# A change to a kernel

A Trainium2 kernel in Tile for eight cores. Each change is traced through the code before it is run; then its result is given, and at the end why.

## The inputs

From the reference program:

~~~python
kernel_name = 'mk_conv_preact_d4_conv_nchw16_r4_77368a'
~~~

The reference program's inputs, by name, type and shape, before any split over the cores:

~~~text
x: bfloat16 [8, 16, 128, 128]
L0_conv_w_experts: bfloat16 [3, 16, 16, 3, 3]
L0_conv_bias: bfloat16 [16]
L0_conv_fc_w: bfloat16 [3, 16]
L0_conv_fc_b: bfloat16 [3]
L1_conv_weight: bfloat16 [16, 1, 3, 3]
L3_conv_w1: bfloat16 [64, 128]
L3_conv_w2: bfloat16 [64, 64]
L3_conv_w3: bfloat16 [64, 64]
L3_conv_w4: bfloat16 [64, 64]
L3_conv_w5: bfloat16 [64, 64]
~~~

## The kernel

This version passes the check below.

~~~python
from contextlib import ExitStack
import numpy as np
import concourse.bass as bass
from concourse import mybir
from concourse.libnrt import PhysicalAddress, get_dma_mask_from_physical, logical_to_physical_core_id
from concourse.mybir import AluOpType as A, ActivationFunctionType as F
BF = mybir.dt.bfloat16
F32 = mybir.dt.float32
WP = 132
def input_shard_spec():
    return {"x": (("core_a", "core_b", "hbm"), None, None, None)}
def _bf16(a):
    return np.ascontiguousarray(a.astype(mybir.dt.np(BF)))
def _consts():
    p = np.arange(128)
    j, c = p // 16, p % 16
    same_c = (c[:, None] == c[None, :]).astype(np.float32)
    gm = ((c[:, None] // 2) == (c[None, :] // 2)).astype(np.float32) / 16.0
    dj = j[:, None] - j[None, :]
    ident = np.eye(128, dtype=np.float32)
    pz = np.arange(96)
    tz, cz, gz = pz // 48, (pz % 48) // 3, pz % 3
    ph = np.zeros((128, 96), np.float32)
    ph[cz, pz] = 1.0
    mk = np.zeros((128, 3, 8), np.float32)
    for dy in range(3):
        for jp in range(8):
            mk[:, dy, jp] = (j == jp + dy - 1)
    dc = (c[:, None] == np.arange(16)[None, :]).astype(np.float32)
    mh = np.zeros((128, 128), np.float32)
    mh[pz, np.where(tz == 1, 7, 0) * 16 + cz] = 1.0
    sel = np.zeros((128, 16), np.float32)
    row = np.arange(64)
    sel[row, (row // 32) * 8 + row % 8] = 1.0
    gs = (p[:, None] // 8 == np.arange(16)[None, :]).astype(np.float32)
    biga = np.concatenate([ident, gm, ph, same_c], 1)
    big = np.concatenate([mh, same_c * (dj >= 0), same_c * (dj <= 0), mk.reshape(128, 24), dc, sel, gs], 1)
    rd = np.zeros((16, 8, 128), np.float32)
    rb = np.zeros((16, 8, 128), np.float32)
    rh = np.zeros((16, 6, 96), np.float32)
    for d in range(8):
        rd[c, d, p] = (j == d)
        rb[c, d, p] = np.abs(j - d) <= 1
    for t in range(2):
        for g in range(3):
            rh[cz, 3 * t + g, pz] = (tz == t) & (gz == g)
    small = np.concatenate([rd.reshape(16, -1), rh.reshape(16, -1), rb.reshape(16, -1)], 1)
    h = np.arange(128)
    cnt1 = np.minimum(h + 8, 127) - np.maximum(h - 8, 0) + 1
    hh = 8 * np.arange(16)[None, :] + j[:, None]
    cnt = cnt1[hh][:, :, None] * cnt1[None, None, :] / 289.0 - 1.0
    return dict(biga=_bf16(biga), big=_bf16(big), small=_bf16(small), cnt=_bf16(cnt.reshape(128, 2048)))
def _flat(t):
    return t.rearrange("p a b -> p (a b)")
def _shift3(ap, off, n):
    f = _flat(ap)
    return bass.AP(f.tensor, f.offset + off, [list(f.ap[0]), [1, 3], [1, n]])
def kernel(tc, ins, outs):
    nc = tc.nc
    POOLQ = (3,)
    order = (
        "P00 V000 P40 V001 V400 P50 V401 M00D1 E001 M40D1 P10 V50D E401 P30 V100 V101 M50D1 M10D1 E501 P41 "
        "V30D E101 P01 M30D1 P20 V41A V01D E301 M41D1 P51 M01G1 V20D E411 P11 V51A M20D1 P42 V11D P31 E201 "
        "M51D1 P21 M11G1 V31D V42A P70 E511 M42D1 V21D E421 P52 M31G1 V700 P60 E012 M21D1 V52D P12 V701 V60D "
        "M52G1 E211 P02 V12D E311 P32 V02A M60D2 P43 V32D M12G1 E521 P22 M02D1 E602 P53 V43D P61 V53D M32G1 "
        "V22A P71 V61D E022 P13 M22G1 V71D E321 P03 E432 V13D M61D2 F20 E221 V03D P33 E612 O20 P23 V33D P62 "
        "E032 V23D F00 V62A P72 O00 E232 M62D1 V72D F10 E621 M72D1 P63 O10 E721 P73 V63D V73A E631 F30 E731 "
        "F40 O30 O40 "
    )
    cdata = _consts()
    K = {k: nc.inline_tensor(v, name="k_" + k) for k, v in cdata.items()}
    out = outs[0]
    xi = ins["x"][0]
    V, S, T, G, Q = nc.vector, nc.scalar, nc.tensor, nc.gpsimd, nc.sync
    with (
        tc.sbuf_pool(name="cst", bufs=1) as cp,
        tc.sbuf_pool(name="act", bufs=1) as ap,
        tc.sbuf_pool(name="sm", bufs=1) as sp,
        tc.sbuf_pool(name="mlp", bufs=3) as mp,
        tc.manual_schedule(),
        ExitStack() as late,
        ExitStack() as front,
    ):
        def cst(name, shape, dt=BF):
            return cp.tile(shape, dt, name="c_" + name)
        def small(name, n=1, dt=F32):
            return sp.tile([128, n], dt, name=name)
        XR = ap.tile([128, 16, 128], BF, name="XR")
        X0 = ap.tile([128, 16, WP], BF, name="X0")
        ZS = ap.tile([32, 16, WP], BF, name="ZS")
        ZX = ap.tile([96, 16, WP], BF, name="ZX")
        E0 = cst("e0", [16, 3, 16, 9])
        CA = cst("ca", [128, cdata["biga"].shape[1]])
        C16 = cst("c16", [16, cdata["small"].shape[1]])
        CB = cst("cb", [128, cdata["big"].shape[1]])
        SW = cst("sw", [16, 13])
        fcb = cst("fcb", [128, 3])
        w1n = cst("w1n", [64, 128])
        WN = [cst(f"wn{l}", [64, 2, 64]) for l in (2, 3, 4)]
        w5n = cst("w5n", [64, 2, 64])
        CNT = cst("cnt", [128, 16, 128])
        Q.dma_start(out=XR[:], in_=xi.rearrange("c (r j) w -> j c r w", j=8))
        w_e = ins["L0_conv_w_experts"]
        Q.dma_start(out=E0[:], in_=w_e[:, :, :, :, :].rearrange("n o c a b -> c n o (a b)"))
        Q.dma_start(out=C16[:], in_=K["small"][:, :])
        Q.dma_start(out=CA[:], in_=K["biga"][:, :])
        warm = small("warm", 2)
        V.memset(warm[:], 0.0)
        S.activation(warm[:, 0:1], warm[:, 1:2], F.Exp)
        xr = xi.rearrange("c (r j) w -> c r j w", j=8)
        Q.dma_start(out=CB[:], in_=K["big"][:, :])
        G.dma_start(out=SW[:, 0:3], in_=ins["L0_conv_fc_w"][:, :].rearrange("n c -> c n"))
        G.dma_start(out=SW[:, 3:4], in_=ins["L0_conv_bias"][:, None])
        G.dma_start(out=SW[:, 4:13], in_=ins["L1_conv_weight"][:, :, :, :].rearrange("c one a b -> c (one a b)"))
        G.dma_start(out=fcb[:], in_=ins["L0_conv_fc_b"][None, :].broadcast_to([128, 3]))
        G.dma_start(out=ZS[0:16, 1:16, 2:130], in_=xr[:, 0:15, 7, :])
        G.dma_start(out=ZS[16:32, 0:15, 2:130], in_=xr[:, 1:16, 0, :])
        G.dma_start(out=ZS[0:16, 0:1, 2:130], in_=xi[:, 1:2, :])
        G.dma_start(out=ZS[16:32, 15:16, 2:130], in_=xi[:, 126:127, :])
        Q.dma_start(out=w1n[:], in_=ins["L3_conv_w1"][:, :])
        for wn, l in zip(WN, (2, 3, 4)):
            Q.dma_start(out=wn[:], in_=ins[f"L3_conv_w{l}"][:, :].unsqueeze(1).broadcast_to([64, 2, 64]))
        Q.dma_start(out=w5n[:], in_=ins["L3_conv_w5"][:, :].unsqueeze(1).broadcast_to([64, 2, 64]))
        Q.dma_start(out=CNT[:], in_=K["cnt"][:, :].rearrange("p (r w) -> p r w", r=16))
        def cut(t, pos, n):
            pos[0] += n
            return t[:, pos[0] - n:pos[0]]
        pa_, pb_ = [0], [0]
        ID, gmb, phb, SC = cut(CA, pa_, 128), cut(CA, pa_, 128), cut(CA, pa_, 96), cut(CA, pa_, 128)
        MHL, VP, VN = cut(CB, pb_, 128), cut(CB, pb_, 128), cut(CB, pb_, 128)
        MK = cut(CB, pb_, 24).rearrange("p (a b) -> p a b", a=3)
        DC, SEL, GS = cut(CB, pb_, 16), cut(CB, pb_, 16), cut(CB, pb_, 16)
        VB = (VP, SC, VN)
        RD = C16[:, 0:1024].rearrange("c (d p) -> c d p", d=8)
        RH = C16[:, 1024:1600].rearrange("c (d p) -> c d p", d=6)
        RB = C16[:, 1600:2624].rearrange("c (d p) -> c d p", d=8)
        HZ = cst("hz", [128, 640])
        V.memset(HZ[:], 0.0)
        mhalf = small("mhalf", 2)
        V.memset(mhalf[:, 0:1], -0.5)
        V.memset(mhalf[:, 1:2], 0.5)
        one = small("one")
        V.memset(one[:], 1.0)
        ones = cst("ones", [128, 128], F32)
        V.memset(ones[:], 1.0)
        onec = cst("onec", [128, 1])
        V.memset(onec[:], 1.0)
        EPS = small("EPS", 2)
        V.memset(EPS[:, 0:1], 0.0)
        V.memset(EPS[:, 1:2], 1e-5)
        Y = ap.tile([128, 16, WP], BF, name="Y")
        ZY = ap.tile([96, 16, WP], BF, name="ZY")
        X1 = ap.tile([128, 16, 128], BF, name="X1")
        X2 = ap.tile([128, 18, 144], BF, name="X2")
        H = ap.tile([128, 18, 128], BF, name="H")
        XN = ap.tile([128, 16, WP], BF, name="XN")
        H3 = ap.tile([128, 18, 128], BF, name="H3")
        WH0 = cst("wh0", [96, 8, 16])
        WF = cst("wf", [128, 2, 5, 128], F32)
        WS = cst("ws", [128, 2, 5, 128])
        W5 = cst("w5", [128, 2, 32])
        V.memset(ZS[:, :, 0:2], 0.0)
        V.memset(ZS[:, :, 130:132], 0.0)
        V.memset(WH0[:], 0.0)
        V.memset(Y[:, :, 0:2], 0.0)
        V.memset(Y[:, :, 130:132], 0.0)
        V.memset(ZY[:], 0.0)
        V.memset(X2[:, :, 0:8], 0.0)
        V.memset(X2[:, :, 136:144], 0.0)
        V.memset(X2[:, 0:18:17, 8:136], 0.0)
        V.memset(H[:, 0:18:17, :], 0.0)
        V.memset(XN[:, :, 0:2], 0.0)
        V.memset(XN[:, :, 130:132], 0.0)
        V.memset(WF[:, :, 4, :], 0.0)
        V.memset(W5[:], 0.0)
        W45 = cst("w45", [128, 2, 2, 64])
        V.memset(W45[:], 0.0)
        if True:
            pr = front.enter_context(tc.psum_pool(name="pr", bufs=6))
            pa = front.enter_context(tc.psum_pool(name="pa", bufs=1))
            SMP = pa.tile([128, 512], F32, name="SMP")
            SM, PW = SMP[:, 0:128], SMP[:, 128:512]
            DUM = pa.tile([128, 512], F32, name="DUM")
            def acc_tile():
                return pr.tile([128, 512], F32, name="acc")
            def heat(n, w=384):
                for _ in range(n):
                    T.matmul(DUM[:, 0:w], HZ[:, 0:128], HZ[:, 128:128 + w], start=True, stop=True)
            def rows(q):
                return slice(4 * q, 4 * q + 4)
            def stat_pre(bn, mm, bias=None, both=None):
                V.bn_aggr(mm[:], bn[:].rearrange("p a b -> p (a b)"))
                if both is not None:
                    V.tensor_tensor(mm[:], mm[:], both, A.add)
                if bias is not None:
                    V.tensor_scalar(mm[:, 0:1], mm[:, 0:1], bias, None, A.add)
                V.scalar_tensor_tensor(mm[:, 1:2], mm[:, 0:1], mm[:, 0:1], mm[:, 1:2], A.mult, A.add)
            def variance(ve, ms):
                V.scalar_tensor_tensor(ve[:], ms[:, 0:1], ms[:, 0:1], ms[:, 1:2], A.mult, A.subtract, reverse1=True)
            def stat_post(ps, tag):
                ms, ve = small("ms" + tag, 2), small("ve" + tag)
                V.tensor_tensor(ms[:], ps, EPS[:], A.add)
                variance(ve, ms)
                return ms, ve
            def power(ve, tag, k=0):
                rs = small("rs" + tag)
                G.tensor_tensor(rs[:], ve[:], mhalf[:, k:k + 1], A.pow)
                return rs
            ME = cst("me", [128, 3, 3, 8, 16])
            MH = cst("mh", [96, 3, 2, 16])
            EV = E0[:].rearrange("c n o d -> c n d o")
            pj = [acc_tile() for b in range(4)]
            def expand(jp):
                dys = [dy for dy in range(3) if 0 <= jp + dy - 1 < 8]
                o_ap = pj[jp // 3][:, (jp % 3) * 144:(jp % 3) * 144 + 144]
                for i, dy in enumerate(dys):
                    T.matmul(o_ap, RD[:, jp + dy - 1, :], EV[:, :, dy * 3:dy * 3 + 3, :],
                             start=(i == 0), stop=(i == len(dys) - 1))
            def me_copy(b):
                n = min(3, 8 - 3 * b)
                S.copy(ME[:, :, :, 3 * b:3 * b + n, :].rearrange("p n d j o -> p (n d) j o"),
                       pj[b][:, :144 * n].rearrange("p (j m o) -> p m j o", j=n, o=16))
            def x0_copy(q):
                S.copy(X0[:, rows(q), 2:130], XR[:, rows(q), :])
            bn0 = sp.tile([128, 3, 6], F32, name="bn0")
            for q in range(3):
                V.bn_stats(bn0[:, q, :], _flat(XR[:, 4 * q:min(4 * q + 4, 11), :]))
            SA = small("SA", 2)
            junk5 = mp.tile([128, 5, 128], BF, name="junk5")
            junk = mp.tile([128, 512], BF, name="junk")
            S.activation(X0[:, 11:16, 2:130], XR[:, 11:16, :], F.Copy, accum_out=SA[:, 0:1])
            S.activation(_flat(junk5[:]), _flat(XR[:, 11:16, :]), F.Square, accum_out=SA[:, 1:2])
            GMF = cst("gmf", [128, 224], F32)
            GM, PH = GMF[:, 0:128], GMF[0:16, 128:224]
            GK, GM75 = cst("gk", [128, 128], F32), cst("gm75", [128, 128], F32)
            S.mul(GK[:], CA[:, 128:256], 1.0 / 2048.0)
            S.mul(GM75[:], CA[:, 128:256], 0.6875)
            S.copy(GMF[:], CA[:, 128:352])
            heat(22)
            for jp in range(4):
                expand(jp)
            T.matmul(SM[:, 0:2], GK[:], SA[:], start=True, stop=False)
            mm0, mt = small("mm0", 2), small("mt")
            stat_pre(bn0, mm0)
            T.matmul(SM[:, 0:2], GM75[:], mm0[:], start=False, stop=True)
            for jp in range(4, 6):
                expand(jp)
            T.matmul(pj[3][:, 96:109], SC[0:16, :], SW[:], start=True, stop=True)
            for jp in range(6, 8):
                expand(jp)
            fcs = small("fcs", 6)
            me_copy(0)
            S.mul(fcs[:, 3:6], fcb[:], 1.0 / 128.0)
            S.mul(fcs[:, 0:3], pj[3][:, 96:99], 0.125)
            wrep = small("wrep", 13)
            S.copy(wrep[:], pj[3][:, 96:109])
            me_copy(1)
            ac = [acc_tile() for q in range(5)]
            PART = [(4 * q, 4) for q in range(3)] + [(12, 2), (14, 2)]
            def part(t, q, off=0, w=128):
                r0, n = PART[q]
                return t[:, r0:r0 + n, off:off + w]
            def acc0(q):
                return ac[q][:, 0:128 * PART[q][1]]
            def id0(q):
                T.matmul(acc0(q), ID, part(XR, q), start=True, stop=False)
            id0(0)
            for t in range(2):
                for g in range(3):
                    T.matmul(pj[3][0:96, 48 * t:48 * t + 48], RH[:, 3 * t + g, :], EV[:, :, 6 * t + g, :],
                             start=(g == 0), stop=(g == 2))
            T.matmul(pj[3][:, 128:192], w1n[:], CA[0:64, 0:64], start=True, stop=True)
            me_copy(2)
            G.tensor_copy(X0[:, :, 1:2], XR[:, :, 1:2])
            G.tensor_copy(X0[:, :, 130:131], XR[:, :, 126:127])
            G.tensor_copy(ZS[:, :, 1:2], ZS[:, :, 3:4])
            G.tensor_copy(ZS[:, :, 130:131], ZS[:, :, 128:129])
            Q.dma_start(out=_flat(ZX[:])[:, 1:2111], in_=_shift3(ZS[:], 0, 2110))
            V.tensor_scalar(mt[:], SA[:, 0:1], 1.0 / 2048.0, None, A.mult)
            V.scalar_tensor_tensor(mt[:], mm0[:, 0:1], 0.6875, mt[:], A.mult, A.add)
            V.tensor_copy(X0[:, rows(0), 2:130], XR[:, rows(0), :])
            ms0, ve0 = stat_post(SM[:, 0:2], "0")
            w1T = cst("w1T", [128, 64])
            S.copy(w1T[:], pj[3][:, 128:192])
            S.copy(MH[:].rearrange("p n t o -> p t n o"), pj[3][0:96, 0:96].rearrange("p (t n o) -> p t n o", t=2, n=3))
            rs0 = power(ve0, "0")
            GR = [(0, 1), (2, 3), (4, 5), (6,), (7,)]
            box = [ap.tile([128, 4, 4 * len(g), 128], BF, name=f"box{i}") for i, g in enumerate(GR)]
            own = nc.partition_id(engines=[mybir.EngineType.Pool, mybir.EngineType.SP])
            cc = late.enter_context(tc.collective(replica_groups=[list(range(8))], shared_outs=[b[:] for b in box], sems=10))
            cc.wait_entry_barrier(synchronizes=[])
            pool_ = small("pool_")
            V.tensor_tensor(pool_[:], mt[:], ms0[:, 0:1], A.subtract)
            fp = small("fp", 3)
            V.tensor_scalar(fp[:], fcs[:, 0:3], pool_[:], None, A.mult)
            ex = small("ex", 4)
            V.tensor_copy(ex[:, 3:4], ms0[:, 0:1])
            mb = small("mb", 2, BF)
            V.tensor_copy(mb[:, 0:1], ms0[:, 0:1])
            b0 = wrep[:, 3:4]
            fr = small("fr", 3)
            V.scalar_tensor_tensor(fr[:], fp[:], rs0[:], fcs[:, 3:6], A.mult, A.add)
            V.tensor_copy(X0[:, rows(1), 2:130], XR[:, rows(1), :])
            lg = SM[:, 16:19]
            T.matmul(lg, ones[:], fr[:], start=True, stop=True)
            id0(1)
            id0(2)
            heat(2)
            id0(3)
            id0(4)
            heat(1)
            nm = small("nm")
            V.tensor_reduce(nm[:], lg, mybir.AxisListType.X, A.max, negate=True)
            smx = small("smx")
            S.activation(ex[:, 0:3], lg, F.Exp, bias=nm[:], accum_out=smx[:])
            S.copy(X0[:, 8:11, 2:130], XR[:, 8:11, :])
            V.reciprocal(smx[:], smx[:])
            V.tensor_scalar(ex[:, 0:3], ex[:, 0:3], smx[:], rs0[:], A.mult, A.mult)
            T.matmul(SM[0:96, 24:28], PH, ex[0:16, :], start=True, stop=True)
            for t in range(2):
                for g in range(3):
                    T.matmul(DUM[0:96, 480:481], RH[:, 3 * t + g, :], SW[:, 4 + 6 * t + g:5 + 6 * t + g],
                             start=(t + g == 0), stop=(t + g == 3))
            T.matmul(DUM[0:16, 384:448], GS, w1T[:], start=True, stop=True)
            w1hf = small("w1hf")
            w1b = sp.tile([16, 64], BF, name="w1b")
            S.copy(w1b[:], DUM[0:16, 384:448])
            S.copy(w1hf[0:96, :], DUM[0:96, 480:481])
            W0 = cst("w0", [128, 3, 128])
            exh = sp.tile([96, 4], F32, name="exh")
            def mix(n, dst, src, e):
                if n == 0:
                    V.tensor_scalar(dst, src, e[:, 0:1], None, A.mult)
                else:
                    V.scalar_tensor_tensor(dst, src, e[:, n:n + 1], dst, A.mult, A.add)
            def mix_dx(n, a, b):
                mix(n, _flat(W0[:, a:b, :]), ME[:, n, a:b].rearrange("p d j o -> p (d j o)"), ex)
            mix_dx(0, 0, 1)
            mix_dx(0, 1, 3)
            mix_dx(1, 0, 1)
            mix_dx(2, 0, 1)
            V.tensor_copy(exh[:], SM[0:96, 24:28])
            mix_dx(1, 1, 3)
            mix(0, WH0[:, 0:8:7, :], MH[:, 0], exh)
            mix_dx(2, 1, 3)
            mix(1, WH0[:, 0:8:7, :], MH[:, 1], exh)
            V.tensor_copy(mb[0:96, 1:2], exh[:, 3:4])
            mix(2, WH0[:, 0:8:7, :], MH[:, 2], exh)
            WHf = _flat(WH0[:])
            bn1 = sp.tile([128, 5, 6], F32, name="bn1")
            BE = small("BE")
            bias0 = BE[:, 0:1]
            def main0(q, dx):
                for i in dx:
                    T.matmul(acc0(q), W0[:, i, :], part(X0, q, 1 + i), start=False, stop=False)
            def halo0(q):
                T.matmul(acc0(q), WHf, part(ZX, q, 2), start=False, stop=True)
            def stat0(q):
                V.bn_stats(bn1[:, q, :], acc0(q))
            for q in range(5):
                main0(q, (0,))
            main0(0, (1, 2))
            halo0(0)
            for i in range(3):
                T.matmul(SM[:, 32:33], W0[:, i, :], mb[:, 0:1], start=(i == 0), stop=False)
            T.matmul(SM[:, 32:33], WHf, mb[0:96, 1:2], start=False, stop=True)
            for q in range(1, 5):
                main0(q, (1, 2))
                halo0(q)
            V.scalar_tensor_tensor(bias0, SM[:, 32:33], -1.0, b0, A.mult, A.add)
            for q in range(5):
                stat0(q)
            ORD = (0, 2, 1, 3, 4, 6, 5, 7)
            pA, pC = acc_tile(), acc_tile()
            for d in range(8):
                T.matmul(pA[:, 64 * d:64 * d + 64], RB[:, ORD[d], :], w1b[:], start=True, stop=True)
            for d in range(8):
                T.matmul(pC[:, 64 * d:64 * d + 64], RD[:, ORD[d], :], w1b[:], start=True, stop=True)
            for i in range(3):
                T.matmul(PW[:, 128 + 64 * i:192 + 64 * i], _flat(WN[i][:]), CA[0:64, 0:64], start=True, stop=True)
            T.matmul(PW[:, 320:336], _flat(w5n[:]), SEL[0:64, :], start=True, stop=True)
            for q in range(5):
                S.activation(part(X1, q).rearrange("p r w -> p (r w)"), acc0(q), F.Identity, bias=bias0)
            E1 = cst("e1", [128, 3, 8], F32)
            e1t = cst("e1t", [128, 3, 8], F32)
            w1s = wrep[:, 4:13].rearrange("p (a b) -> p a b", a=3)
            for dy in range(3):
                tgt = E1 if dy == 0 else e1t
                G.tensor_tensor(tgt[:], MK[:, dy].unsqueeze(1).broadcast_to([128, 3, 8]),
                                w1s[:, dy].unsqueeze(2).broadcast_to([128, 3, 8]), A.mult)
                if dy:
                    G.tensor_tensor(E1[:], E1[:], e1t[:], A.add)
            W1u = cst("w1u", [128, 24, 16])
            G.tensor_tensor(W1u[:], _flat(E1[:]).unsqueeze(2).broadcast_to([128, 24, 16]),
                            DC.unsqueeze(1).broadcast_to([128, 24, 16]), A.mult)
            ac = [acc_tile() for q in range(4)]
            def res1(q):
                T.matmul(ac[q][:], ID, X1[:, rows(q), :], start=True, stop=False)
            res1(0)
            res1(1)
            mm1 = small("mm1", 2)
            stat_pre(bn1, mm1, bias0)
            T.matmul(SM[:, 40:42], GM, mm1[:], start=True, stop=True)
            res1(2)
            res1(3)
            ms1, ve1 = stat_post(SM[:, 40:42], "1")
            rs1 = power(ve1, "1")
            heat(5)
            for q in (0, 1, 3):
                S.activation(Y[:, rows(q), 2:130], X1[:, rows(q), :], F.Abs, scale=-1.0, bias=ms1[:, 0:1])
            ta = mp.tile([128, 4, 128], BF, name="ta")
            V.tensor_scalar(ta[:], X1[:, rows(2), :], ms1[:, 0:1], None, A.subtract)
            W1 = cst("w1", [128, 3, 128])
            V.tensor_scalar(_flat(W1[:]), _flat(W1u[:]), rs1[:], None, A.mult)
            V.scalar_tensor_tensor(Y[:, rows(2), 2:130], ta[:], -1.0, ta[:], A.mult, A.max)
            ZYf = _flat(ZY[:])
            def top(e, r0, n):
                e.dma_start(out=ZYf[0:48, r0 * WP + 1:(r0 + n) * WP - 1], in_=_shift3(Y[112:128], (r0 - 1) * WP, n * WP - 2))
            def bot(e, r0, n):
                e.dma_start(out=ZYf[48:96, r0 * WP + 1:(r0 + n) * WP - 1], in_=_shift3(Y[0:16], (r0 + 1) * WP, n * WP - 2))
            top(Q, 1, 7)
            bot(G, 0, 7)
            top(Q, 8, 8)
            bot(G, 7, 8)
            S.copy(WF[:, :, 0:4:2, :], pA[:].rearrange("p (u k f) -> p u k f", u=2, k=2))
            def main1(q, dx=(0, 1, 2)):
                for i in dx:
                    T.matmul(ac[q][:], W1[:, i, :], Y[:, rows(q), 1 + i:129 + i], start=False, stop=False)
            def halo1(q):
                T.matmul(ac[q][:], W1H[:], ZY[:, rows(q), 2:130], start=False, stop=True)
            main1(0)
            T.matmul(SM[0:96, 48:49], PH, rs1[0:16, :], start=True, stop=True)
            rsh = sp.tile([96, 1], F32, name="rsh")
            V.tensor_copy(rsh[:], SM[0:96, 48:49])
            W1H = cst("w1hl", [96, 128])
            V.tensor_scalar(W1H[:], MHL[0:96, :], w1hf[0:96, :], rsh[:], A.mult, A.mult)
            main1(1)
            main1(2)
            halo1(0)
            main1(3, (0,))
            halo1(1)
            halo1(2)
            main1(3, (1, 2))
            halo1(3)
            S.mul(WF[:, :, 1:4:2, :], pC[:].rearrange("p (u k f) -> p u k f", u=2, k=2), -1.0)
            S.copy(WF[:, 0, 4, 0:64], pC[:, 448:512])
            S.copy(WF[:, 1, 4, 64:128], pC[:, 0:64])
            WT = []
            for i in range(3):
                pt = PW[:, 128 + 64 * i:192 + 64 * i]
                wt = cst(f"wt{i}", [128, 2, 64])
                S.copy(wt[:, 0, :], pt)
                S.mul(wt[:, 1, :], pt, -1.0)
                WT.append(wt)
            p5 = PW[:, 320:336]
            for k in range(2):
                for sg in range(2):
                    S.mul(W5[64 * k:64 * k + 64, sg, 16 * k:16 * k + 16], p5[64 * k:64 * k + 64, :], (0.025, -0.025)[sg])
            SQ = small("SQ", 10)
            V.memset(SQ[:, 8:9], 0.0)
            V.memset(SQ[:, 9:10], 2048.0 * 1e-5)
            s2, s16 = {}, {}
            for q in range(4):
                s2[q] = cst(f"s2{q}", [128, 4, 144])
            def x2(q):
                return X2[:, 1 + 4 * q:5 + 4 * q, :]
            def add2(e, q):
                e.tensor_tensor(s2[q][:, :, 0:142], x2(q)[:, :, 0:142], x2(q)[:, :, 1:143], A.add)
            def evac2(q):
                S.activation(x2(q)[:, :, 8:136], ac[q][:].rearrange("p (a b) -> p a b", a=4), F.Identity,
                             accum_out=SQ[:, 2 * q:2 * q + 1])
            def square(q):
                S.activation(junk[:], ac[q][:], F.Square, accum_out=SQ[:, 2 * q + 1:2 * q + 2])
            CL = small("CL", 4)
            for i in range(3):
                for hf in range(2):
                    T.matmul(PW[64 * hf:64 * hf + 64, 336 + i:337 + i], WT[i][0:64, 1, :], onec[0:64, :], start=True, stop=True)
            for i in range(4):
                T.matmul(PW[32 * i:32 * i + 32, 339:340], W5[:, 1, :], onec[:], start=True, stop=True, tile_position=(0, 32 * i))
            p45 = PW[:, 340:372].rearrange("p (s o) -> p s o", s=2)
            T.matmul(p45, WN[2][:].rearrange("p a b -> p (a b)"), W5[0:64, :, 0:16], start=True, stop=True)
            for q in range(4):
                evac2(q)
            S.copy(CL[:], PW[:, 336:340])
            for q in range(4):
                square(q)
            CLH = small("CLH", 2, BF)
            S.copy(CLH[:, 0:1], CL[:, 2:3])
            S.activation(CLH[:, 1:2], CLH[:, 0:1], F.Identity, scale=-1.0, bias=CL[:, 2:3])
            for k in range(2):
                for b in range(2):
                    o = 32 * k + 16 * b
                    S.copy(W45[64 * k:64 * k + 64, :, b, o:o + 16], p45[64 * k:64 * k + 64])
            ncl3 = small("ncl3")
            S.mul(ncl3[:], CL[:, 2:3], -1.0)
            av = [acc_tile() for q in range(4)]
            WH17 = (0,)
            def x17(q):
                V.tensor_tensor(H[:, 1 + 4 * q:5 + 4 * q, :], H[:, 1 + 4 * q:5 + 4 * q, :], x2(q)[:, :, 16:144], A.add)
            def xpart(q, i, lo, start=False):
                o = av[q][:].rearrange("p (r w) -> p r w", r=4)[:, lo:4, :]
                T.matmul(o, VB[i], X2[:, 4 * q + i + lo:4 * q + i + 4, 16:144], start=start, stop=False)
            def xsum(q):
                for i in (1, 2, 0):
                    xpart(q, i, 1 if q == 1 and i == 0 else 0, start=(i == 1))
            def vsum(q, part=(0, 1, 2)):
                for i in part:
                    T.matmul(av[q][:], VB[i], H[:, 4 * q + i:4 * q + i + 4, :], start=(q in WH17 and i == 0), stop=False)
                if q == 0:
                    xpart(0, 2, 3)
            def wide(q, k, st={}):
                if k == 0:
                    st[q] = mp.tile([128, 4, 144], BF, name="s4"), mp.tile([128, 4, 144], BF, name="s8")
                a4, a8 = st[q]
                if k == 0:
                    V.tensor_tensor(a4[:, :, 0:140], s2[q][:, :, 0:140], s2[q][:, :, 2:142], A.add)
                elif k == 1:
                    V.tensor_tensor(a8[:, :, 0:136], a4[:, :, 0:136], a4[:, :, 4:140], A.add)
                else:
                    V.tensor_tensor(H[:, 1 + 4 * q:5 + 4 * q, :], a8[:, :, 0:128], a8[:, :, 8:136], A.add)
            cl = [CL[:, i:i + 1] for i in range(3)]
            b5 = small("b5")
            add2(G, 2)
            add2(G, 3)
            add2(V, 0)
            wide(0, 0)
            add2(V, 1)
            wide(0, 1)
            wide(1, 0)
            wide(0, 2)
            wide(1, 1)
            x17(0)
            wide(1, 2)
            wide(2, 0)
            wide(2, 1)
            for q in (1, 2, 3):
                xsum(q)
            vsum(0)
            wide(2, 2)
            T.matmul(SM[:, 52:62], GK[:], SQ[:], start=True, stop=True)
            for i in range(4):
                for k in range(2):
                    T.matmul(SM[32 * i:32 * i + 32, 76:77], W5[:, 0, :], CLH[:, k:k + 1], start=(k == 0), stop=(k == 1), tile_position=(0, 32 * i))
            S.activation(b5[:], SM[:, 76:77], F.Identity, bias=CL[:, 3:4])
            ms2, ve2 = small("ms2", 2), small("ve2")
            DM = cst("dm", [128, 128])
            V.tensor_reduce(ms2[:], SM[:, 52:62].rearrange("p (q s) -> p s q", s=2), mybir.AxisListType.X, A.add)
            variance(ve2, ms2)
            sd2 = power(ve2, "2", 1)
            CE, RQ, c0r = small("CE", 2), small("RQ", 2), small("c0r")
            c0, rq = CE[:, 0:1], RQ[:, 0:1]
            sq, sqf = small("sq", 1, BF), small("sqf")
            G.tensor_scalar(sq[:], sd2[:], 289.0, 0.0, A.mult, A.add)
            G.tensor_copy(sqf[:], sq[:])
            V.tensor_scalar(DM[:], ID, ms2[:, 0:1], -289.0, A.mult, A.mult)
            wide(3, 0)
            DS = cst("ds", [128, 128])
            V.tensor_scalar(DS[:], ID, sd2[:], 289.0, A.mult, A.mult)
            wide(3, 1)
            wide(3, 2)
            V.reciprocal(rq, sqf[:])
            G.tensor_scalar(c0, ms2[:, 0:1], -289.0, 0.0, A.mult, A.add)
            G.tensor_tensor(c0r[:], c0, rq, A.mult)
            G.tensor_tensor(RQ[:, 1:2], rq, rq, A.mult)
            G.tensor_scalar(CE[:, 1:2], sqf[:], sqf[:], 1e-5, A.mult, A.mult)
            def edges(t, r0, n):
                return t[:, r0:r0 + n, :].rearrange("p r (g e) -> p r g e", e=8)[:, :, 0:16:15, :]
            def mpass(q):
                o = av[q][:].rearrange("p (r w) -> p r w", r=4)
                lo, n = (1, 3) if q == 0 else (0, 3) if q == 3 else (0, 4)
                T.matmul(edges(o, lo, n), DM[:], edges(CNT, 4 * q + lo, n), start=False, stop=False)
                if q in (0, 3):
                    T.matmul(o[:, q, :], DM[:], CNT[:, 5 * q, :], start=False, stop=False)
            def close(q):
                T.matmul(av[q][:], DS[:], X2[:, 1 + 4 * q:5 + 4 * q, 8:136], start=False, stop=True)
            vsum(1)
            for q in range(4):
                mpass(q)
            vsum(2, (0, 1))
            close(0)
            close(1)
            vsum(2, (2,))
            close(2)
            vsum(3)
            close(3)
            heat(9)
            bn3 = sp.tile([128, 4, 6], F32, name="bn3")
            for q in range(4):
                V.bn_stats(bn3[:, q, :], av[q][:])
                S.activation(XN[:, rows(q), 2:130], av[q][:].rearrange("p (r w) -> p r w", r=4), F.Identity, scale=rq, bias=c0r[:])
            def sums(q, e, k, st={}):
                if k == 0:
                    st[q] = mp.tile([128, 4, 128], BF, name="t3")
                    e.tensor_tensor(st[q][:], XN[:, rows(q), 1:129], XN[:, rows(q), 3:131], A.add)
                else:
                    e.tensor_tensor(H3[:, 1 + 4 * q:5 + 4 * q, :], st[q][:], XN[:, rows(q), 2:130], A.add)
            sums(0, G, 0)
            sums(0, G, 1)
            mm3 = small("mm3", 2)
            stat_pre(bn3, mm3, both=CE[:])
            T.matmul(SM[:, 72:74], GM, mm3[:], start=True, stop=True)
            sums(1, V, 0)
            ms3, ve3 = small("ms3", 2), small("ve3")
            V.tensor_tensor(ms3[:], SM[:, 72:74], RQ[:], A.mult)
            variance(ve3, ms3)
            rs3 = power(ve3, "3b")
            m3 = ms3[:, 0:1]
            M3 = small("M3", 2, BF)
            S.copy(XN[:, 8:16, 1:131:129], m3.unsqueeze(2).broadcast_to([128, 8, 2]))
            S.copy(M3[:, 0:1], m3)
            S.mul(H3[:, 0:18:17, :], m3.unsqueeze(2).broadcast_to([128, 2, 128]), 3.0)
            sums(1, V, 1)
            S.activation(H3[:, 1:9, 0:128:127], H3[:, 1:9, 0:128:127], F.Identity, bias=m3)
            V.tensor_tensor(M3[:, 1:2], m3, M3[:, 0:1], A.subtract)
            sums(2, V, 0)
            V.tensor_scalar(_flat(WS[:, 0, 0:2, :]), _flat(WF[:, 0, 0:2, :]), rs3[:], None, A.mult)
            S.activation(_flat(WS[:, 0, 2:5, :]), _flat(WF[:, 0, 2:5, :]), F.Copy, scale=rs3[:])
            S.activation(_flat(WS[:, 1, :, :]), _flat(WF[:, 1, :, :]), F.Copy, scale=rs3[:])
            sums(2, V, 1)
            sums(3, V, 0)
            sums(3, V, 1)
        OUT = ap.tile([128, 4, 512], BF, name="OUT")
        front.close()
        with tc.psum_pool(name="pm", bufs=4) as pm, tc.sbuf_pool(name="hh", bufs=1) as hp:
            sends, held = [x[1] for x in order.split() if x[0] == "O"], []
            def transfers(arm, g, sem, r0, r1):
                us = GR[g]
                q, nj, j0 = us[0] // 2, 4 * len(us), 4 * (us[0] % 2)
                rank = arm.logical % 8
                root = logical_to_physical_core_id(arm.logical - rank, arm.node_id_4, trn_type="TRN2")
                pa = PhysicalAddress.from_phys(root)
                es = [e for e in range(16) if get_dma_mask_from_physical(arm.pa.phys, root) >> e & 1]
                per = len(es) // nj
                tr = []
                for j in range(nj):
                    p0 = 16 * (j0 + j)
                    d = dict(rid=pa.rid, pnc=pa.pnc, write_sem=cc.sems[sem].sem)
                    tr.append(bass.RemoteDMATransfer(
                        dma_engine_mask=sum(1 << e for e in es[per * j:per * j + per]),
                        pieces=[([OUT[p0:p0 + 16, q, 128 * r:128 * r + 128]],
                                 [bass.Dst(box[g][16 * rank:16 * rank + 16, r, j, :], **d)]) for r in range(r0, r1)]))
                return tr, per * nj
            def send(g, r0=0, r1=4):
                held.extend((g, a, a + 2, 2 * g + a // 2) for a in range(r0, r1, 2))
                if sends.index(str(held[0][0])) >= 3 and len(held) < 4:
                    return
                inc = {h: {} for h in held}
                for arm in tc.SwitchCoreId([mybir.EngineType.Pool], n=256):
                    rank = arm.logical % 8
                    for h in held:
                        tr, k = transfers(arm, h[0], h[3], h[1], h[2])
                        if rank:
                            inc[h][rank] = k
                            cc.remote_dma_fused(tr)
                with tc.If(own == 0):
                    for h, a, b, _ in held:
                        us, n = GR[h], sends.index(str(h))
                        q, nj, j0 = us[0] // 2, 4 * len(us), 4 * (us[0] % 2)
                        for k in range(a, b):
                            h0 = 32 * q + 8 * k + j0
                            (Q if k < (4, 3, 0, 0, 0)[n] else G).dma_start(out=out[0, :, h0:h0 + nj, :].rearrange("c j w -> j c w"),
                                        in_=OUT[16 * j0:16 * j0 + 16 * nj, q, 128 * k:128 * k + 128])
                    for w in held:
                        h, a, b, sem = w
                        us = GR[h]
                        q = us[0] // 2
                        cc.wait_inc(cc.sems[sem], sum(inc[w].values()), acquire=[box[h][:, a:b]])
                        ov = out[1:8, :, 32 * q:32 * q + 32, :]
                        if len(us) == 2:
                            Q.dma_start(out=ov[:, :, 8 * a:8 * b].rearrange("a c h w -> (a c) (h w)"), in_=box[h][16:128, a:b].rearrange("p r j w -> p (r j w)"))
                        else:
                            ov = ov.rearrange("a c (r jj j) w -> (a c) r jj (j w)", jj=2, j=4)[:, a:b, us[0] % 2, :]
                            Q.dma_start(out=ov, in_=box[h][16:128, a:b].rearrange("p r j w -> p r (j w)"))
                held.clear()
            HT = [hp.tile([128, 8, 2, 512], BF, name=f"h{c}") for c in "xme"]
            HE = hp.tile([128, 16, 128], BF, name="he3")
            HM3, HE3 = [[_flat(t[:])[:, 0:2048] for t in ts] for ts in ((XR, X1, X0, Y), (X2, H, CNT, HE))]
            def unit(t, u, b, n=1):
                o = 1024 * (u % 2) + 512 * b
                return t[u // 2][:, o:o + 512 * n]
            neg = {}
            ps_, po_ = {}, {}
            cl0 = small("cl0")
            W4 = small("W4", 8)
            G.memset(W4[:, 0:2], -1.0)
            G.memset(W4[:, 2:4], -3.0)
            BI = pm.tile([128, 2, 512], F32, name="ps")
            def bias_l0():
                for i in range(2):
                    T.matmul(BI[:, 0, 2 * i:2 * i + 2], WS[:, 0, 3 - i, :], M3[:], start=True, stop=True)
                V.scalar_tensor_tensor(W4[:, 4:8], BI[:, 0, 0:4], 1.0, W4[:, 0:4], A.mult, A.mult, accum_out=cl0[:])
            def span(t, u, n=1):
                return t[:, u:u + n].rearrange("p u k f -> p (u k f)")
            last_ = {}
            def after_split(first):
                slots.append(None)
                old = slots[-5] if len(slots) > 4 else None
                for v in old or ():
                    tc.add_manual_dep(first.ins, v.ins.name, mybir.DependencyInfo(mybir.DependencyClass.Sync, mybir.DependencyReason.DATA), reason="slot reuse")
            slots, slot_of = [None], {}
            def step_p(u8, l):
                q, u = u8 // 2, u8 % 2
                ps = ps_[u8] = pm.tile([128, 2, 512], F32, name="ps")
                mms = []
                if l == 0:
                    for k in range(2):
                        mm = [(WS[:, u, 2 * k + 1, :], XN[:, 4 * q:4 * q + 4, 2:130]), (WS[:, u, 2 * k, :], H3[:, 1 + 4 * q:5 + 4 * q, :])]
                        if u == k:
                            mm.append((WS[:, u, 4, :], H3[:, 4 * q + 2 * u:4 * q + 2 * u + 4, :]))
                        if k and len(slots) == 1:
                            bias_l0()
                        for i, (w, r) in enumerate(mm):
                            mms.append(T.matmul(ps[:, k, :], w, r, start=(i == 0), stop=(i == len(mm) - 1)))
                else:
                    w = WT[l - 1]
                    for i, (sg, t) in enumerate(zip((0, 1, 0), HT)):
                        for b in range(2):
                            for a in range(2):
                                sl = slice(64 * a, 64 * a + 64)
                                mms.append(T.matmul(ps[64 * (b ^ a):64 * (b ^ a) + 64, a, :], w[sl, sg, :], t[sl, u8, b ^ a, :],
                                                    start=(i == 0), stop=(i == 2)))
                after_split(mms[0])
                last_[u8] = mms[-1]
                slot_of[u8] = len(slots) - 1
            def step_v(u8, l, how):
                if how in "01":
                    dst, src = HT[0][:, u8, int(how), :], ps_[u8][:, int(how), :]
                else:
                    dst, src = span(HT[0], u8), _flat(ps_[u8][:])
                b = cl[l - 1] if l else cl0[:]
                if l == 3:
                    for k in range(2):
                        if how not in "01" or int(how) == k:
                            neg[u8, k] = how in "A1"
                    dst = unit(HM3, u8, int(how)) if how in "01" else unit(HM3, u8, 0, 2)
                    if how in "A1":
                        v = S.activation(dst, src, F.Relu, scale=-1.0, bias=ncl3[:])
                    else:
                        v = V.tensor_scalar(dst, src, b, 0.0, A.add, A.min)
                elif how in "A1":
                    v = S.activation(dst, src, F.Identity, bias=b)
                else:
                    v = V.tensor_scalar(dst, src, b, None, A.add)
                if how in "01":
                    if how == "0" and l == 0:
                        tc.declare_no_dep(v.ins, last_[u8].ins, reason="other bank")
                    mates = slots[slot_of[u8]] or []
                    for m in mates:
                        tc.declare_no_dep(v.ins, m.ins, reason="other bank")
                    slots[slot_of[u8]] = mates + [v]
            def step_f(g):
                po_[g] = pm.tile([128, 2, 512], F32, name="ps")[:, 0, :]
                mms = []
                for i, (w, sg, t) in enumerate(((W45, 0, HT[0]), (W45, 1, HT[1]), (W45, 0, HT[2]), (W5, 1, HM3), (W5, 0, HE3))):
                    for s_i in range(2):
                        for u in GR[g]:
                            if w is W45:
                                o = 64 * (u % 2)
                                mms.append(T.matmul(po_[g][o:o + 64], W45[:, sg, s_i, :], t[:, u, s_i, :],
                                                    start=(i == 0 and s_i == 0), stop=False, tile_position=(0, o)))
                                continue
                            o = 64 * (u % 2) + 32 * s_i
                            sn = 0 if t is HM3 and neg[u, s_i] else sg
                            mms.append(T.matmul(po_[g][o:o + 32], w[:, sn, :], unit(t, u, s_i),
                                                start=False, stop=(i == 4), tile_position=(0, o)))
                after_split(mms[0])
            def step_o(g):
                q, u = GR[g][0] // 2, GR[g][0] % 2
                p = slice(64 * u, 64 * u + 64 * len(GR[g]))
                for a, b in ((0, 2), (2, 4)) if str(g) == sends[4] else ((0, 4),):
                    c = slice(128 * a, 128 * b)
                    V.scalar_tensor_tensor(OUT[p, q, c].rearrange("p (r w) -> p r w", w=128), po_[g][p, c].rearrange("p (r w) -> p r w", w=128), b5[p, :],
                                           XN[p, 4 * q + a:4 * q + b, 2:130], A.add, A.add)
                    send(g, a, b)
            for step in order.split():
                k, a = step[0], int(step[1])
                if k == "P":
                    step_p(a, int(step[2]))
                elif k == "V":
                    step_v(a, int(step[2]), step[3])
                elif k == "M":
                    n = int(step[4])
                    (G if step[3] == "G" else V).tensor_scalar(span(HT[1], a, n), span(HT[0], a, n), 0.0, None, A.min)
                elif k == "E":
                    n = int(step[3])
                    if step[2] != "3":
                        S.activation(span(HT[2], a, n), span(HT[1], a, n), F.Exp)
                        continue
                    hv = [(u, b) for u in range(a, a + n) for b in range(2)]
                    while hv:
                        m = 1
                        while m < len(hv) and neg[hv[m]] == neg[hv[0]]:
                            m += 1
                        S.activation(unit(HE3, *hv[0], m), unit(HM3, *hv[0], m), F.Exp, scale=-1.0 if neg[hv[0]] else 1.0)
                        hv = hv[m:]
                elif k == "F":
                    step_f(a)
                elif k == "O":
                    step_o(a)
~~~

## The check

Each version is built for the chip and then run in the instruction-level simulator with its race detector on. The run must end, and the outputs must be finite and agree with the reference within bounds. A version can fail by a data race, a semaphore race, a deadlock, NaN or inf, wrong values, a read of memory that it has not written, or a refusal by the build. The simulator fills memory that was never written with NaN and refuses most reads of bytes that still belong to an earlier tile. Tile gives a tile its slot at its first write; tiles of one tag take their slots in the order in which the code first writes them, while other ready work may be reordered; a deadlock over slots is found when the kernel is built.

## Change 1, to the kernel above

~~~diff
--- before.py
+++ after.py
@@ -59,13 +59,13 @@
     nc = tc.nc
     POOLQ = (3,)
     order = (
-        "P00 V000 P40 V001 V400 P50 V401 M00D1 E001 M40D1 P10 V50D E401 P30 V100 V101 M50D1 M10D1 E501 P41 "
-        "V30D E101 P01 M30D1 P20 V41A V01D E301 M41D1 P51 M01G1 V20D E411 P11 V51A M20D1 P42 V11D P31 E201 "
-        "M51D1 P21 M11G1 V31D V42A P70 E511 M42D1 V21D E421 P52 M31G1 V700 P60 E012 M21D1 V52D P12 V701 V60D "
-        "M52G1 E211 P02 V12D E311 P32 V02A M60D2 P43 V32D M12G1 E521 P22 M02D1 E602 P53 V43D P61 V53D M32G1 "
-        "V22A P71 V61D E022 P13 M22G1 V71D E321 P03 E432 V13D M61D2 F20 E221 V03D P33 E612 O20 P23 V33D P62 "
-        "E032 V23D F00 V62A P72 O00 E232 M62D1 V72D F10 E621 M72D1 P63 O10 E721 P73 V63D V73A E631 F30 E731 "
-        "F40 O30 O40 "
+        "P00 P20 V00A V200 P40 V201 M00D1 E001 V400 P30 M20D1 V401 E201 M40D1 P10 V30D E401 P21 V100 M30G1 "
+        "V101 P41 M10D1 V211 V210 E101 P01 V41D P11 V01A M21D1 P50 M41G1 V11D E301 E211 M01D1 P70 M11D1 V50D "
+        "E012 P31 V70D P02 E411 M50D1 P12 M70G1 V02D V31A P60 V12D E501 P51 V60A M02D1 M31G1 M12D1 P22 V51D "
+        "E022 M60D1 V22D P03 E602 M51G1 P13 V03D P42 E311 V13D P71 V421 P61 V420 E511 V71D P52 M42G1 E032 P32 "
+        "V52D F00 V61A V32D M71G1 E421 M52D1 P43 M22D2 E521 O00 P53 E321 V43D M61G1 P33 E711 V53D P72 E221 "
+        "V33D P23 E432 F20 V720 V23D E611 P62 V721 O20 E232 M72D1 F10 V62D E721 M62D1 P73 O10 E621 P63 V73D "
+        "F40 V63D E731 E631 F30 O40 O30 "
     )
     cdata = _consts()
     K = {k: nc.inline_tensor(v, name="k_" + k) for k, v in cdata.items()}
~~~

### Trace

1. There is one hunk. It replaces the seven lines of the `order` string, so it re-sequences the `step_*` calls. No tile, shape, weight or tag changes. It touches `HT[0..2]`, `HM3`, `HE3`, the four slots of tag `ps` (2 banks each), the `slots` list and `declare_no_dep` pairs, and the send order through `sends`. Some `V` and `M` steps change engine or get split.

2. The parser. `P u l` runs matmuls into a fresh `ps` tile, and `V` evacuates it. `M` writes `HT[1]` from `HT[0]`, and `E` writes `HT[2]`, or `HE3` when `step[2]` is "3". `F g` accumulates `HT[0..2]`, `HM3` and `HE3` of the units in `GR[g]`, and `O g` drains it. The code sits under `tc.manual_schedule()`, and Tile derives a read's producer from the accesses already traced. A consumer placed before its producer therefore gets no edge to it.

3. Do the PSUM slots still turn over? First writes run P00, BI, P20, P40, then P30, P10, P21, P41, P01, P11, P50, P70, P31, P02, P12, P60 and so on. It is enough that each tile is drained before the fourth allocation after it.
   - First trips: P00 is drained by V00A before P30. BI is drained inside `bias_l0` during P00. P20 is drained by V200 and V201 before P21. P40 is drained by V401 before P41.
   - Middle: P31 by V31A before P51, P42 by V421 and V420 before P32, P71 by V71D before F00, P61 by V61A before P43, F00 by O00 before P72.
   - Last: P72 by V721 before F10, P23 by V23D before P73, F20 by O20 before P63, P62 by V62D before F40, F10 by O10 before F30.

   Every allocation finds a drained slot in code order, so no slot cycle arises.

4. Do the split evacuations keep their protection at reuse? `after_split` appends and then takes `slots[-5]`, so index n looks at n-4. P20 has index 2 and P21 index 6, so P21 receives the manual edges to V200 and V201. P40 (index 3) pairs with P41 (index 7). P10 (index 5) pairs with P11 (index 9). P21 pairs with P50. P42 pairs with P32, and P72 with F10. P30 (index 4) finds `slots[0]`, which is `None`, and it takes BI's bytes, read by one vector instruction. P00 is evacuated whole by V00A, which declares nothing away, so the ordinary release covers it. P10 (index 5) takes P00's bytes.

   The two halves of a split lie in separate banks (512 fp32 each). The Trainium skill's PSUM page confines collisions to one bank and quadrant, so the vector half and the scalar half do not meet. V211 before V210 swaps the pair symmetrically, since the second declares against the first through `mates`.

5. `V200` and `V100` use `how == "0"` at layer 0 and drop the edge to `last_[u8]`. That matmul has k = 1 and writes `ps[:, 1, :]`, the other bank. The bank 0 matmuls were issued earlier and keep their edges. This closes.

6. Layer chains per unit, by position in the new string.
   - Unit 0: P00, V00A, M00D1, E001, P01, V01A, M01D1, E012, P02, V02D, M02D1, E022, P03, V03D, E032, F00. In order.
   - Unit 1: V100, V101, M10D1, E101, P11, V11D, M11D1, E012, P12, V12D, M12D1, E022, P13, V13D, E032, F00. In order.
   - Unit 2: M20D1, E201, P21, M21D1, E211, P22, V22D, M22D2, E221, P23, V23D, E232, F10. In order.
   - Unit 3: V30D, M30G1, E301, P31, V31A, M31G1, E311, P32, V32D, M22D2 (n = 2 covers 2 and 3), E321, P33, V33D, E232, F10. In order.
   - Unit 4: M40D1, E401, P41, M41G1, E411, P42, V421, V420, M42G1, E421, P43, V43D, E432, F20. In order.
   - Unit 5: E501, P51, M51G1, E511, P52, M52D1, E521, P53, V53D, E432, F20. In order.
   - Unit 6: V60A, M60D1, E602, P61, V61A, M61G1, E611, P62, V62D, M62D1, E621, P63, V63D, E631, F30. In order.
   - Unit 7: V70D, M70G1, E602, P71, M71G1, E711, P72, V720, V721, M72D1, E721, P73, V73D, and then the tail.

7. The tail reads "P63 V73D F40 V63D E731 E631 F30 O40 O30". `GR[4]` is `(7,)`, so F40 consumes unit 7. Is its layer 3 exponential already written? `step_f(4)` ends with the pair `(W5, 0, HE3)` and issues `T.matmul(..., unit(t, u, s_i), ...)` for s_i = 0 and 1. `unit(HE3, 7, b)` selects `HE3[3]` at offset 1024 + 512·b, which is columns 1024 to 2047 of `HE`. The only step that writes those columns is E731, through `S.activation(unit(HE3, *hv[0], m), ...)`, and it stands two tokens after F40. The previous string had "E731 F40".

8. Could those bytes hold something from earlier? `HE = hp.tile([128, 16, 128], BF, name="he3")` belongs to pool `hh`, opened in this phase, and no memset touches it. Its other half, unit 6, is written by E631, later still. So at F40 the tile has had no write at all, not even the first write that gives it a slot. The partners `X2`, `H` and `CNT` in `HE3` carry old contents, but `HE` does not. PE issue order offers no rescue, because no edge makes F40 wait for E731. E731 would instead be ordered after F40's read.

9. The sends. `sends` becomes 0, 2, 1, 4, 3. O40 has index 3 and holds two entries, so `send` returns. O30 equals `sends[4]`, so it runs in two halves and reaches four held entries at the second, which flushes. Semaphores 2·g + a//2 stay distinct: 8 and 9 for g = 4, 6 and 7 for g = 3. No fault here.

10. Weighing. Slots, splits, chains for units 0 to 6 and the sends all close. The one fault is F40 reading columns 1024 to 2047 of `HE` before any instruction writes that tile, which is certain on every schedule because the code order itself puts the read first. The forecast is a read of never-written memory. NaN carried into `po_[4]` would be the later symptom of the same read.

Verdict before the run: it reads memory that it has not written, or goes out of bounds (chance of passing: 2 in 100).

### Result

The version read memory that it had not written, or went out of bounds.

~~~text
concourse.bass_interp.WorkerFailure: Worker process crashed during simulation: 1 (exit code 1), 2 (exit code 1), 3 (exit code 1), 4 (exit code 1), 5 (exit code 1), 6 (exit code 1), 7 (exit code 1), 8 (exit code 1)
Worker 1 raised RuntimeError: Attempt to read data for sbuf tensor he3_704 (id: 131) accessed memory that's uninitialized
(The other workers' errors are in this exception's `raised`, and on stderr.)
~~~

## Trying a fix

Steps 7 and 8 found this fault: `he3_704` is the `he3` tile `HE`, and the uninitialized read that worker 1 reports, with all eight workers down, is F40 reading unit 7 there. E731 must precede F40, after V73D has set `neg` and written its `HM3` input.

~~~diff
--- before.py
+++ after.py
@@ -66,5 +66,5 @@
         "V52D F00 V61A V32D M71G1 E421 M52D1 P43 M22D2 E521 O00 P53 E321 V43D M61G1 P33 E711 V53D P72 E221 "
         "V33D P23 E432 F20 V720 V23D E611 P62 V721 O20 E232 M72D1 F10 V62D E721 M62D1 P73 O10 E621 P63 V73D "
-        "F40 V63D E731 E631 F30 O40 O30 "
+        "E731 F40 V63D E631 F30 O40 O30 "
     )
     cdata = _consts()
~~~

E731 now follows V73D and first writes columns 1024 to 2047 of `HE`, so F40 gets a producer edge. F30 already follows E631. The order of the `ps` tiles stays: F40 takes the bytes of P62, drained by V62D, and F30 those of F10, drained by O10. No space changes. The risk left is a fault in the sends or in the split evacuations that the early stop hid; recounting their order shows none. Chance of passing: 90 in 100.

The patched version passed the check.

The patched version passed in the simulator; it was not run on a chip. The patch cures the fault: E731 now writes the half of `HE` that F40 reads, so the closing matmuls depend on it. It gives up only F40's place ahead of E731 and adds no further order. The run confirms the new string as a whole, sends and split evacuations included, but tests none of them alone, and not every timing.

## Why change 1 failed

Tile derives the producer of a read from the accesses already traced, as the trace states, so in a hand-written `order` string the reads of a step get producer edges only to writers that stand before it. Before the change, "E731" stood just before "F40", and that order protected the read. The check adds that memory never written may as a rule not be read.

A chip would be harmed: with nothing ordering the write before the read, TensorE would multiply leftover SBUF bytes into unit 7's output (not run).

The trace in hindsight. The forecast was right, and by the right cause. Step 7 decided it, by finding the writer of the columns two tokens after F40, and step 8 confirmed that no earlier write or memset fills `HE`. Step 5 leaves out V400, and the chains in step 6 leave out steps such as V211 and V210 for unit 2, V41D for unit 4, V51D for unit 5 and V71D for unit 7; all stand in order in the string, so these omissions change nothing. That the patched version passes supports, in that run, the closures on slots, split evacuations and sends, whose order it keeps.

To carry over. When a hand-written step order is rearranged, check for every consumer that each operand's last producer stands earlier in the string, especially in the tail where one group's final exponential meets its closing matmuls.
